# A change to a kernel

A Trainium2 kernel in raw Bass. Each change is traced through the code before it is run; then its result is given, and at the end why.

## The inputs

From the reference program:

~~~python
kernel_name = 'mk_xattn_ffn_d1_seqx_r4_41db5a'
~~~

The reference program's inputs, by name, type and shape:

~~~text
x: float32 [8, 256, 256]
ctx_1024: float32 [8, 120, 256]
mask_SxS2_bk1: bool [256, 120]
mask_BxS2_bf0: bool [8, 120]
L0_xattn_Wq: float32 [256, 256]
L0_xattn_bq: float32 [256]
L0_xattn_Wk: float32 [256, 256]
L0_xattn_bk: float32 [256]
L0_xattn_Wv: float32 [256, 256]
L0_xattn_bv: float32 [256]
L0_xattn_Wo: float32 [256, 256]
L0_xattn_bo: float32 [256]
L0_ffn_router_w: float32 [256, 8]
L0_ffn_router_b: float32 [8]
L0_ffn_expert_w: float32 [8, 256, 256]
L0_ffn_expert_b: float32 [8, 256]
~~~

## The kernel

This version passes the check below. Parts that the changes do not touch are left out, as marked.

~~~python
from contextlib import ExitStack
import concourse.bass as bass
from concourse import mybir
F32 = mybir.dt.float32
F32R = mybir.dt.float32r
BF16 = mybir.dt.bfloat16
U8 = mybir.dt.uint8
U32 = mybir.dt.uint32
I32 = mybir.dt.int32
ALU = mybir.AluOpType
ACT = mybir.ActivationFunctionType
AX_X = mybir.AxisListType.X
P = 128
BIG = float(2 ** 100)
EPS = 1e-5
def xattn_moe_kernel(nc, x, ctx_in, masks_in, Wq, Wk, Wv, Wo, bq_bk, bv, bo,
                     router_w, router_b, expert_w, expert_b, out):
    B, T, D = x.shape
    S = ctx_in.shape[3]
    E = router_w.shape[1]
    H = 16
    DK = D // H
    SCALE = 1.0 / float(DK) ** 0.5
    KC = D // P
    TH = T // P
    G = 4
    NQ = H // G
    NP = TH * 2
    NF = 8
    NT = B * TH
    M0 = 8
    FB = (0, 5, B)
    NSP = [(FB[p + 1] - FB[p]) * TH for p in range(2)]
    NBP = [n + E - 1 for n in NSP]
    NB = sum(NBP)
    HR = 20
    CW = D + 4
    C_GATE, C_ID, C_MEAN, C_DEV = D, D + 1, D + 2, D + 3
    NS = max(NSP)
    CAPR = P + NS * P
    U0 = CAPR // P
    es = ExitStack()
    bias_d = nc.dram_tensor("expert_bias_parts", [2, E, D], F32).ap()
    rows_d = [nc.dram_tensor(f"rows_by_expert_{p}", [E * CAPR, CW], F32).ap() for p in range(2)]
    out_rows = out.rearrange("b t d -> (b t) d")
    with es:
        def sb(name, shape, dt=F32):
            return es.enter_context(nc.sbuf_tensor(name, shape, dt))
        def sem(name):
            return es.enter_context(nc.semaphore(name))
        identf = sb("identf", [P, P])
        identb = sb("identb", [P, P], BF16)
        idm = sb("idm", [P, S], BF16)
        sel = sb("sel", [P, M0, S], BF16)
        ind8 = sb("ind8", [P, 8])
        ind = sb("ind", [P, 2])
        iota8 = sb("iota8", [P, E])
        mhalf = sb("mhalf", [P, TH])
        w_nat = sb("w_nat", [P, 4, KC, D])
        ew = sb("ew", [P, KC, E, D])
        r_nat = sb("r_nat", [P, KC, E])
        bqk = sb("bqk", [P, 2, KC])
        bv_b = sb("bv_b", [P, D])
        bo_b = sb("bo_b", [P, D])
        rb_b = sb("rb_b", [P, E])
        eb = sb("eb", [E, D])
        am8 = sb("am8", [P, T + B], U8)
        amf = sb("amf", [P, T], BF16)
        kpf = sb("kpf", [P, B])
        xr = sb("xr", [P, NT, CW])
        ctxs = sb("ctxs", [P, B, KC, S])
        st1 = sb("st1", [P, TH, 6])
        mv1 = sb("mv1", [P, TH, 2])
        rs1 = sb("rs1", [P, TH])
        ve1 = sb("ve1", [P, TH])
        xn = sb("xn", [P, TH, D])
        xT = sb("xT", [P, KC, T])
        qH = sb("qH", [P, 3, KC, T], F32R)
        qL = sb("qL", [P, 3, KC, T], F32R)
        kH = sb("kH", [P, KC, S], F32R)
        kL = sb("kL", [P, 2, KC, S])
        kbH = sb("kbH", [P, 3, KC, 2, S], F32R)
        kbL = sb("kbL", [P, 3, KC, 2, S], F32R)
        va = sb("va", [S, 3, H, 2, DK])
        nm = sb("nm", [P, 2, TH, KC, M0], BF16)
        tT = sb("tT", [P, B, KC, T], BF16)
        mg = sb("mg", [P, TH])
        mr = sb("mr", [P, TH])
        nanf = sb("nanf", [P, 2, TH])
        pr = sb("pr", [S, 2 * NP // 2, KC, T])
        ou = sb("ou", [P, H // G, T])
        rd = sb("rd", [P, TH, H])
        on = sb("on", [P, TH, D])
        oT = sb("oT", [P, KC, T])
        st2 = sb("st2", [P, TH, 6])
        rs2 = sb("rs2", [P, NT])
        nb2 = sb("nb2", [P, NT])
        ve2 = sb("ve2", [P, TH])
        hT = sb("hT", [P, KC, T])
        utri = sb("utri", [P, P], BF16)
        onesb = sb("onesb", [P, P], BF16)
        bo3 = sb("bo3", [P, D], BF16)
        bor = sb("bor", [P, 2, D])
        tri8 = sb("tri8", [P, E, E])
        j128 = sb("j128", [P, E, NS])
        jblk = sb("jblk", [P, NBP[0]])
        jrow = sb("jrow", [P, NBP[0]])
        zer = sb("zer", [P, CW])
        oh = sb("oh", [P, NT, E], BF16)
        cum = sb("cum", [P, NT + 2, E], BF16)
        tot = sb("tot", [P, E])
        cmpn = sb("cmpn", [P, E, NS])
        nblk = sb("nblk", [P, E])
        trin = sb("trin", [P, E, E])
        endb = sb("endb", [P, E])
        first = sb("first", [P, E])
        rk = sb("rk", [P, TH, E])
        slot = sb("slot", [P, NT], U32)
        done = sb("done", [P, NBP[0], E + 1])
        mine = sb("mine", [P, NBP[0], E])
        place = sb("place", [P, NBP[0], E])
        bef = sb("bef", [P, NBP[0]])
        be = sb("be", [P, 2, 20], I32)
        ra = sb("ra", [P, 2, 20], I32)
        hb = sb("hb", [P, HR, CW])
        ob = sb("ob", [P, HR, D])
        ebs = sb("ebs", [E, 2, D], F32R)
        ebp = sb("ebp", [P, E, D], F32R)
        oner = sb("oner", [P, P], F32R)
        warm = sb("warm", [P, 512], BF16)
        bT = sb("bT", [P, 3, KC, P])
        lg = sb("lg", [P, TH, E])
        mx8 = sb("mx8", [P, TH, 8])
        ix8 = sb("ix8", [P, TH, 8], U32)
        ixf = sb("ixf", [P, TH])
        lc = sb("lc", [P, TH, E])
        le = sb("le", [P, TH, E])
        sm = sb("sm", [P, TH])
        ps = [es.enter_context(nc.psum_tensor(f"ps{i}", [P, 512], F32)) for i in range(8)]
        TR, PJ, OV = ps[0], ps[1], ps[7]
        SC = ps[2:6]
        RT = ps[6]
        RTk = RT[:, :].rearrange("p (k t) -> p k t", k=KC)
        TRk = TR[:, :].rearrange("p (k t) -> p k t", k=KC)
        PJk = PJ[:, :].rearrange("p (k t) -> p k t", k=KC)
        OVg = OV[:, :].rearrange("p (g t) -> p g t", g=2)
        def tile_row(r):
            return slice(32 * r, 32 * r + 32)
        NCONST = 12
        NLATE = 12
        S_ = {}
        def s(name):
            if name not in S_:
                S_[name] = sem(name)
            return S_[name]
        for n in ("d_w0 d_w1 d_w2 d_w3 d_e d_bqk d_mk d_bv d_bias d_z0 d_z1 d_c0 d_c1 d_sc0 d_sc1 d_ebs d_ebp "
                  "c_pool c_late c_ebp c_warm c_dve a_T a_mk a_kbH a_kbL "
                  "g_r1 g_r2 p_xT p_q p_k p_v p_st p_pv p_mx p_T p_ot p_on p_op p_hT p_lg "
                  "a_tT a_xT a_qH a_kH a_exp a_oT a_hT a_hn a_le "
                  "v_ve1 v_xn v_qL v_kL v_va v_mx v_on v_x1 v_ve2 v_nb v_lc v_oh "
                  "a_ov g_bo p_rk v_slot v_be a_eb v_eb p_bT a_bT a_ob p_by v_by "
                  "dve").split() + [f"d_x{b}" for b in range(B)] + [f"d_hb{i}" for i in range(HR)] + [f"d_o{i}" for i in range(HR)]:
            s(n)
        block = es.enter_context(nc.Block())
        ITER = range(-1, B)
        def phase(b):
            return int(b >= FB[1])
        def phase_of_block(j):
            return int(j >= NBP[0])
        def place_in_cum(t):
            return t + phase(t // TH)
        def hidden_bank(b):
            return PJk if B - 3 <= b < B - 1 else TRk
        TURN = [SC[0][:, 0:D], SC[1][:, 0:D]]
        PROD = [SC[2][:, 0:D], SC[3][:, 0:D], OV[:, 0:D]]
        def tiles(b):
            return slice(TH * b, TH * b + TH)
        @block.sync
        def _(sp):
            def load(b):
                sp.dma_start(xr[:, tiles(b), 0:D], x[b].rearrange("(h p) d -> p h d", p=P)).then_inc(s(f"d_x{b}"), 16)
            load(0)
            sp.dma_start(ctxs[:, 0, :, :], ctx_in[:, 0, :, :]).then_inc(s("d_c0"), 16)
            sp.dma_start(bqk[:, :, :], bq_bk).then_inc(s("d_bqk"), 16)
            sp.dma_start(am8[:, :], masks_in).then_inc(s("d_mk"), 16)
            load(1)
            sp.dma_start(bv_b[:, :], bv.partition_broadcast(P)).then_inc(s("d_bv"), 16)
            sp.dma_start(rb_b[:, :], router_b.partition_broadcast(P)).then_inc(s("d_bias"), 16)
            sp.dma_start(eb[:, :], expert_b).then_inc(s("d_bias"), 16)
            sp.dma_start(r_nat[:, :, :], router_w.rearrange("(k p) e -> p k e", p=P)).then_inc(s("d_bias"), 16)
            for n in range(3):
                sp.dma_start(bo_b[32 * n:32 * n + 1, :], bo.rearrange("(o d) -> o d", o=1)).then_inc(s("d_bias"), 16)
            sp.wait_ge(s("d_w2"), 16)
            for b in range(2, B):
                load(b)
            for k in range(KC):
                sp.dma_start(ew[:, k, :, :], expert_w.rearrange("e (k p) d -> k p e d", p=P)[k]).then_inc(s("d_e"), 16)
            sp.wait_ge(s("c_dve"), 3)
            zeros = zer[:, :].unsqueeze(1).to_broadcast([P, E, CW])
            sp.dma_start(rows_d[0].rearrange("(e r) d -> r e d", e=E)[0:P], zeros).then_inc(s("d_z0"), 16)
            sp.wait_ge(s("a_eb"), 1)
            sp.wait_ge(s("v_eb"), 1)
            sp.dma_start(bias_d.rearrange("n e d -> e n d"), ebs[:, :, :].bitcast(F32)).then_inc(s("d_ebs"), 16)
            sp.wait_ge(s("d_ebs"), 16)
            sp.wait_ge(s("c_ebp"), 2 + E // 2)
            for n in range(2):
                sp.dma_start(ebp[n:n + 1, :, :].bitcast(F32), bias_d[n:n + 1]).then_inc(s("d_ebp"), 16)
            sp.dma_start(rows_d[1].rearrange("(e r) d -> r e d", e=E)[0:P], zeros).then_inc(s("d_z1"), 16)
            rows = {}
            def load_addresses(p, n):
                some = range(n, min(n + 4, NBP[p]))
                _, values = nc.values_load_multi_w_load_instructions(
                    ra[0:1, p, some.start:some.stop], (mybir.EngineType.SP,), min_val=0, max_val=E * CAPR - P,
                    skip_runtime_bounds_check_because="a block starts at most CAPR - P rows into its expert's range")
                rows.update(zip(some, values))
            def load_block(j):
                p = phase_of_block(j)
                n = j - NBP[0] * p
                if n % 4 == 0 and n:
                    load_addresses(p, n)
                if j >= HR:
                    sp.wait_ge(s(f"d_o{j % HR}"), 16 * (j // HR))
                sp.dma_start(hb[:, j % HR, :], rows_d[p][bass.ds(rows[n], P), :]).then_inc(s(f"d_hb{j % HR}"), 16)
            for p in range(2):
                sp.wait_ge(s("v_be"), 2 * p + 1)
                load_addresses(p, 0)
                sp.wait_ge(s(f"d_z{p}"), 16)
                sp.wait_ge(s(f"d_sc{p}"), 16 * NSP[p])
                for j in range(NBP[p]):
                    load_block(NBP[0] * p + j)
            for i in range(HR):
                sp.wait_ge(s(f"d_o{i}"), 16 * len([j for j in range(NB) if j % HR == i]))
        @block.gpsimd
        def _(pool):
            c = s("c_pool")
            pool.memset(identf[:, :], 0.0).then_inc(c, 1)
            pool.memset(identb[:, :], 0.0).then_inc(c, 1)
            pool.memset(idm[:, :], 0.0).then_inc(c, 1)
            pool.memset(ind8[:, :], 1.0).then_inc(c, 1)
            pool.memset(mhalf[:, :], -0.5).then_inc(c, 1)
            pool.wait_ge(c, 5)
            for m in (identf, identb):
                pool.affine_select(out=m[:, :], in_=m[:, :], compare_op=ALU.not_equal, fill=1.0,
                                   base=0, pattern=[[-1, P]], channel_multiplier=1).then_inc(c, 1)
            pool.affine_select(out=idm[:, :], in_=idm[:, :], compare_op=ALU.not_equal, fill=1.0,
                               base=-M0, pattern=[[-1, S]], channel_multiplier=1).then_inc(c, 1)
            pool.affine_select(out=ind8[:, :], in_=ind8[:, :], compare_op=ALU.is_ge, fill=0.0,
                               base=0, pattern=[[-DK, 8]], channel_multiplier=1).then_inc(c, 1)
            pool.wait_ge(c, 9)
            pool.tensor_copy(sel[:, :, :], idm[:, :].unsqueeze(1).to_broadcast([P, M0, S])).then_inc(c, 1)
            pool.affine_select(out=ind8[:, :], in_=ind8[:, :], compare_op=ALU.is_ge, fill=0.0,
                               base=DK - 1, pattern=[[DK, 8]], channel_multiplier=-1).then_inc(c, 1)
            pool.wait_ge(c, 10)
            pool.affine_select(out=sel[:, :, :], in_=sel[:, :, :], compare_op=ALU.not_equal, fill=1.0,
                               base=0, pattern=[[-1, M0], [0, S]], channel_multiplier=1).then_inc(c, 1)
            def late_constants():
                n = s("c_late")
                pool.iota(iota8[:, :], pattern=[[1, E]], base=0, channel_multiplier=0,
                          allow_small_or_imprecise_dtypes=True).then_inc(n, 1)
                pool.memset(utri[:, :], 1.0).then_inc(n, 1)
                pool.memset(tri8[:, :, :], 1.0).then_inc(n, 1)
                pool.memset(onesb[:, :], 1.0).then_inc(n, 1)
                pool.iota(j128[:, :, :], pattern=[[CAPR, E], [P, NS]], base=P, channel_multiplier=0,
                          allow_small_or_imprecise_dtypes=True).then_inc(n, 1)
                pool.iota(jrow[:, :], pattern=[[P, NBP[0]]], base=0, channel_multiplier=0,
                          allow_small_or_imprecise_dtypes=True).then_inc(n, 1)
                pool.iota(jblk[:, :], pattern=[[1, NBP[0]]], base=0, channel_multiplier=0,
                          allow_small_or_imprecise_dtypes=True).then_inc(n, 1)
                for p in range(2):
                    pool.iota(cum[:, TH * FB[p] + p, :], pattern=[[U0, E]], base=1, channel_multiplier=0,
                              allow_small_or_imprecise_dtypes=True).then_inc(n, 1)
                pool.iota(xr[:, :, C_ID].bitcast(I32), pattern=[[P, NT]], base=0, channel_multiplier=1).then_inc(n, 1)
                pool.wait_ge(n, NLATE - 2)
                pool.affine_select(out=utri[:, :], in_=utri[:, :], compare_op=ALU.is_gt, fill=0.0,
                                   base=0, pattern=[[1, P]], channel_multiplier=-1).then_inc(n, 1)
                pool.affine_select(out=tri8[:, :, :], in_=tri8[:, :, :], compare_op=ALU.is_ge, fill=0.0,
                                   base=0, pattern=[[1, E], [-1, E]], channel_multiplier=0).then_inc(n, 1)
            def bias_operands():
                n = s("c_ebp")
                pool.memset(oner[:, :].bitcast(F32), 0.0).then_inc(n, 1)
                for e in range(0, E, 2):
                    pool.memset(ebp[:, e:e + 2, :].bitcast(F32), 0.0).then_inc(n, 1)
                pool.wait_ge(n, 1)
                pool.memset(oner[0:2, :].bitcast(F32), 1.0).then_inc(n, 1)
            def rsqrt1(b):
                pool.wait_ge(s("v_ve1"), b + 1)
                if b >= 1:
                    pool.wait_ge(s("v_xn"), b)
                pool.tensor_tensor(rs1[:, :], ve1[:, :], mhalf[:, :], ALU.pow).then_inc(s("g_r1"), 1)
            def output_bias():
                n = s("g_bo")
                pool.wait_ge(s("d_bias"), 16 * 6)
                pool.memset(bo3[:, :], 0.0).then_inc(n, 1)
                pool.wait_ge(n, 1)
                pool.tensor_copy(bo3[0:1, :], bo_b[0:1, :]).then_inc(n, 1)
                pool.tensor_copy(bo3[32:33, :], bo_b[32:33, :]).then_inc(n, 1)
                pool.tensor_copy(bo3[64:65, :], bo_b[64:65, :]).then_inc(n, 1)
                pool.wait_ge(n, 4)
                pool.tensor_tensor(bor[32:33, 0, :], bo_b[32:33, :], bo3[32:33, :], ALU.subtract).then_inc(n, 1)
                pool.tensor_tensor(bor[64:65, 0, :], bo_b[64:65, :], bo3[64:65, :], ALU.subtract).then_inc(n, 1)
                pool.wait_ge(n, 6)
                pool.tensor_copy(bo3[32:33, :], bor[32:33, 0, :]).then_inc(n, 1)
                pool.tensor_copy(bo3[64:65, :], bor[64:65, 0, :]).then_inc(n, 1)
                pool.wait_ge(n, 8)
                pool.tensor_tensor(bor[64:65, 1, :], bor[64:65, 0, :], bo3[64:65, :], ALU.subtract).then_inc(n, 1)
                pool.wait_ge(n, 9)
                pool.tensor_copy(bo3[64:65, :], bor[64:65, 1, :]).then_inc(n, 1)
                pool.wait_ge(n, 10)
            def rsqrt2(b):
                pool.wait_ge(s("v_ve2"), b + 1)
                pool.tensor_tensor(rs2[:, tiles(b)], ve2[:, :], mhalf[:, :], ALU.pow).then_inc(s("g_r2"), 1)
            def scatter(b):
                p = phase(b)
                if b == FB[p]:
                    pool.wait_ge(s(f"d_z{p}"), 16)
                    pool.wait_ge(s("c_late"), NLATE)
                pool.wait_ge(s("v_slot"), b + 1)
                for t in range(TH * b, TH * b + TH):
                    pool.indirect_dma_start(rows_d[p], bass.IndirectOffsetOnAxis(ap=slot[:, t:t + 1], axis=0),
                                            xr[:, t, :], None).then_inc(s(f"d_sc{p}"), 16)
            def store_block(j):
                pool.wait_ge(s("v_by"), j + 1)
                pool.indirect_dma_start(out_rows, bass.IndirectOffsetOnAxis(
                    ap=hb[:, j % HR, C_ID:C_ID + 1].bitcast(U32), axis=0), ob[:, j % HR, :], None,
                    bounds_check=B * T - 1, oob_is_err=False).then_inc(s(f"d_o{j % HR}"), 16)
            rsqrt1(0)
            rsqrt1(1)
            for i in ITER:
                A, C = i + 2, i - 1
                if i == -1:
                    late_constants()
                if 0 <= i - 3:
                    scatter(i - 3)
                if A + 1 < B:
                    rsqrt1(A + 1)
                if i == -1:
                    output_bias()
                if i == 1:
                    bias_operands()
                if 0 <= C < B:
                    rsqrt2(C)
            scatter(B - 3)
            store_block(0)
            rsqrt2(B - 1)
            for j in range(1, 4):
                store_block(j)
            scatter(B - 2)
            store_block(4)
            scatter(B - 1)
            for j in range(5, NB):
                store_block(j)
        RT_LG = RT[:, 256:256 + TH * E].rearrange("p (h e) -> p h e", h=TH)
        RT_RK = RT[:, 272:272 + TH * E].rearrange("p (h e) -> p h e", h=TH)
        RT_TOT = RT[:, 288:288 + E]
        RTb = RT[:, 0:KC * T // 2].bitcast(BF16).rearrange("p (c t) -> p c t", c=KC)
        @block.tensor
        def _(pe):
            def three(out_ap, l, r):
                n = 0
                for k in range(KC):
                    for a, c in ((l[0], r[0]), (l[0], r[1]), (l[1], r[0])):
                        n += 1
                        t = pe.matmul(out_ap, a(k), c(k), start=(n == 1), stop=(n == 3 * KC))
                return t
            def turn4(bank, src):
                for k in range(KC):
                    for h in range(TH):
                        t = pe.transpose(bank[:, k, h * P:(h + 1) * P], src(h, k), identf[:, :])
                return t
            def full(out_ap, l, r):
                for k in range(KC):
                    t = pe.matmul(out_ap, l(k), r(k), start=(k == 0), stop=(k == KC - 1))
                return t
            def a_keys(b):
                if b == 0:
                    pe.wait_ge(s("d_w1"), 16)
                pe.wait_ge(s("d_c1") if b else s("d_c0"), 16)
                for m in range(KC):
                    t = full(TR[:, m * S:(m + 1) * S], lambda k: w_nat[:, 1, k, m * P:(m + 1) * P],
                             lambda k: ctxs[:, b, k, :])
                t.then_inc(s("p_k"), 1)
            def a_values(b):
                if b == 0:
                    pe.wait_ge(s("d_w2"), 16)
                read("v_kL", b)
                full(TR[0:S, 0:D], lambda k: ctxs[:, b, k, :], lambda k: w_nat[:, 2, k, :]).then_inc(s("p_v"), 1)
            def a_x_turn(b):
                pe.wait_ge(s("v_xn"), b + 1)
                turn4(PJk, lambda h, k: xn[:, h, k * P:(k + 1) * P]).then_inc(s("p_xT"), 1)
            def a_queries(b):
                pe.wait_ge(s("a_xT"), b + 1)
                if b == 0:
                    pe.wait_ge(s("d_w0"), 16)
                for m in range(KC):
                    t = full(PJk[:, m, :], lambda k: w_nat[:, 0, k, m * P:(m + 1) * P], lambda k: xT[:, k, :])
                t.then_inc(s("p_q"), 1)
            def mx(b, h):
                if h == 0:
                    pe.wait_ge(s("a_kbH"), b + 1)
                    pe.wait_ge(s("a_tT"), b + 1)
                    pe.wait_ge(s("a_qH"), KC * (b + 1))
                for r in range(NP):
                    if b >= 1:
                        pe.wait_ge(s("a_exp"), 2 * NP * (b - 1) + NP * h + r + 1)
                    elif h == 1:
                        pe.wait_ge(s("v_mx"), r + 1)
                    pe.matmul(SC[r][:, 0:G * S], tT[:, b, 0, h * P:(h + 1) * P],
                              idm[:, :].unsqueeze(1).to_broadcast([P, G, S]), start=True, stop=False)
                for c in range(KC):
                    for r in range(NP):
                        t = pe.matmul(SC[r][:, c * 2 * S:(c + 1) * 2 * S], qH[tile_row(r), b % 3, c, h * P:(h + 1) * P],
                                      kbH[tile_row(r), b % 3, c, :, :], start=False, stop=(c == KC - 1))
                        if c == KC - 1:
                            t.then_inc(s("p_mx"), 1)
            def turn_max(b):
                pe.wait_ge(s("v_mx"), 2 * NP * (b + 1))
                for c in range(KC):
                    for h in range(TH):
                        t = pe.transpose(RTb[0:M0, c, h * P:(h + 1) * P], nm[:, b % 2, h, c, :], identb[:, :])
                t.then_inc(s("p_T"), 1)
            def st(b, e):
                if e == 0:
                    pe.wait_ge(s("a_T"), b + 1)
                    pe.wait_ge(s("a_kbL"), b + 1)
                    pe.wait_ge(s("v_qL"), b + 1)
                for r in range(NP):
                    if e == 1 and b + 1 < B:
                        pe.wait_ge(s("v_mx"), 2 * NP * (b + 1) + r + 1)
                    elif e == 1:
                        pe.wait_ge(s("a_exp"), 2 * NP * b + r + 1)
                    pe.matmul(SC[r][0:S, :], sel[:, 2 * r + e, :], tT[:, b, :, :], start=True, stop=False)
                for c in range(KC):
                    for n3, (kb, q) in enumerate(((kbH, qH), (kbL, qH), (kbH, qL))):
                        for r in range(NP):
                            t = pe.matmul(SC[r][0:S, c * T:(c + 1) * T], kb[tile_row(r), b % 3, c, e, :],
                                          q[tile_row(r), b % 3, c, :], start=False, stop=(c == KC - 1 and n3 == 2))
                            if c == KC - 1 and n3 == 2:
                                t.then_inc(s("p_st"), 1)
            def pv(b, g):
                pe.wait_ge(s("a_exp"), 2 * (NQ * b + g) + 2)
                pe.wait_ge(s("v_va"), b + 1)
                if g % 2 == 0 and NQ * b + g:
                    pe.wait_ge(s("a_ov"), 2 * b + g // 2)
                for j in range(G):
                    t = pe.matmul(OVg[32 * j:32 * j + 32, g % 2, :], va[:, b % 3, G * g + j, :, :],
                                  pr[:, 2 * (g % 2) + j // 2, j % 2, :], start=True, stop=True)
                t.then_inc(s("p_pv"), 1)
            def c_out_turn(b):
                pe.wait_ge(s("a_ov"), 2 * b + 2)
                for h, bank in ((1, PJ), (0, TR)):
                    if h == 0:
                        read("v_va", b + 3)
                    else:
                        read("v_x1", b - 1)
                        read("v_qL", b + 2)
                    for g in range(H // G):
                        t = pe.transpose(bank[:, g * P:(g + 1) * P], ou[:, g, h * P:(h + 1) * P], identf[:, :])
                    t.then_inc(s("p_ot"), 1)
            def c_norm_turn(b):
                pe.wait_ge(s("v_on"), TH * (b + 1))
                turn4(TRk, lambda h, k: on[:, h, k * P:(k + 1) * P]).then_inc(s("p_on"), 1)
            def c_project(b):
                pe.wait_ge(s("a_oT"), b + 1)
                if b == 0:
                    pe.wait_ge(s("d_w3"), 16)
                    pe.wait_ge(s("c_late"), NLATE)
                    pe.wait_ge(s("g_bo"), 10)
                for h in range(TH):
                    pe.matmul(PJk[:, h, :], onesb[:, :], bo3[:, :], start=True, stop=False)
                    for k in range(KC):
                        t = pe.matmul(PJk[:, h, :], oT[:, k, h * P:(h + 1) * P], w_nat[:, 3, k, :],
                                      start=False, stop=(k == KC - 1))
                t.then_inc(s("p_op"), 1)
            def c_hidden_turn(b):
                pe.wait_ge(s("a_hn"), b + 1)
                turn4(hidden_bank(b), lambda h, k: xr[:, TH * b + h, k * P:(k + 1) * P]).then_inc(s("p_hT"), 1)
            def c_logits(b):
                pe.wait_ge(s("a_hT"), b + 1)
                if b == 0:
                    pe.wait_ge(s("d_bias"), 16 * 6)
                if b >= 1:
                    pe.wait_ge(s("v_lc"), b)
                    pe.wait_ge(s("v_slot"), b)
                if b == FB[1]:
                    pe.wait_ge(s("v_be"), 2)
                for h in range(TH):
                    t = full(RT_LG[:, h, :], lambda k: hT[:, k, h * P:(h + 1) * P], lambda k: r_nat[:, k, :])
                t.then_inc(s("p_lg"), 1)
            def r_ranks(b):
                pe.wait_ge(s("v_oh"), b + 1)
                if b >= 1:
                    pe.wait_ge(s("v_slot"), b)
                for h in range(TH):
                    t = TH * b + h
                    pe.matmul(RT_RK[:, h, :], utri[:, :], oh[:, t, :], start=True, stop=False)
                    m = pe.matmul(RT_RK[:, h, :], onesb[:, :], cum[:, place_in_cum(t), :], start=False, stop=True)
                if b + 1 in FB:
                    m = pe.matmul(RT_TOT, onesb[:, :], cum[:, place_in_cum(t) + 1, :], start=True, stop=True)
                m.then_inc(s("p_rk"), 1)
# ... lines 500 to 537 left out
            def read(name, b, per=1):
                if 0 <= b < B:
                    pe.wait_ge(s(name), per * (b + 1))
            def keep_warm(n, bank=SC[3]):
                for _ in range(n):
                    pe.matmul(bank[:, :], warm[:, 0:P], warm[:, :], start=True, stop=True)
# ... lines 544 to 552 left out
            for i in ITER:
                A, M, C, R = i + 2, i + 1, i - 1, i - 2
# ... lines 555 to 652 left out
        def _(act):
            def block_copy(m):
                act.wait_ge(s("p_bT"), m + 1)
                if m >= 3:
                    act.wait_ge(s("p_by"), m - 2)
                act.activation(bT[:, m % 3, :, :], TURN[m % 2], ACT.Copy).then_inc(s("a_bT"), 1)
            def block_residual(m):
                if m >= HR:
                    act.wait_ge(s(f"d_o{m % HR}"), 16 * (m // HR))
                row = hb[:, m % HR, :]
                act.activation(ob[:, m % HR, :], row[:, 0:D], ACT.Identity, scale=row[:, C_DEV:C_DEV + 1],
                               bias=row[:, C_MEAN:C_MEAN + 1]).then_inc(s("a_ob"), 1)
            def block_step(j):
                if j < NB:
                    block_copy(j)
                if j >= 1:
                    block_residual(j - 1)
            def exp(b, e):
                for r in range(NP):
                    act.wait_ge(s("p_st"), 2 * NP * b + NP * e + r + 1)
                    if b or e:
                        act.wait_ge(s("p_pv"), NQ * b + 2 * e - 1 + r // 2)
                    act.activation(pr[:, r, :, :], SC[r][0:S, :], ACT.Exp, scale=SCALE).then_inc(s("a_exp"), 1)
            def out_copy(b, half):
                act.wait_ge(s("p_pv"), 4 * b + 2 * half + 2)
                if b >= 1:
                    act.wait_ge(s("p_ot"), TH * b)
                act.activation(ou[:, 2 * half:2 * half + 2, :], OVg, ACT.Copy).then_inc(s("a_ov"), 1)
            def keys_high(b):
                act.wait_ge(s("p_k"), b + 1)
                if b >= 1:
                    act.wait_ge(s("v_kL"), b)
                    act.wait_ge(s("a_kbH"), b)
                for m in range(KC):
                    act.activation(kH[:, m, :], TR[:, m * S:(m + 1) * S], ACT.Identity,
                                   bias=bqk[:, 1, m:m + 1]).then_inc(s("a_kH"), 1)
            def x_high(b):
                act.wait_ge(s("p_xT"), b + 1)
                if b >= 1:
                    act.wait_ge(s("p_q"), b)
                act.activation(xT[:, :, :], PJ[:, :], ACT.Copy).then_inc(s("a_xT"), 1)
            def queries_high(b):
                act.wait_ge(s("p_q"), b + 1)
                for m in range(KC):
                    act.activation(qH[:, b % 3, m, :], PJk[:, m, :], ACT.Identity,
                                   bias=bqk[:, 0, m:m + 1]).then_inc(s("a_qH"), 1)
            def gate_exp(b):
                act.wait_ge(s("v_lc"), b + 1)
                act.activation(le[:, :, :], lc[:, :, :], ACT.Exp).then_inc(s("a_le"), 1)
            def norm_high(b):
                act.wait_ge(s("p_on"), b + 1)
                if b >= 1:
                    act.wait_ge(s("p_op"), b)
                act.activation(oT[:, :, :], TR[:, :], ACT.Copy).then_inc(s("a_oT"), 1)
            def hidden_high(b):
                act.wait_ge(s("p_hT"), b + 1)
                if b >= 1:
                    act.wait_ge(s("p_lg"), b)
                act.activation(hT[:, :, :], hidden_bank(b), ACT.Copy).then_inc(s("a_hT"), 1)
            def max_copy(b):
                act.wait_ge(s("p_T"), b + 1)
                act.activation(tT[0:M0, b, :, :], RTb[0:M0], ACT.Copy).then_inc(s("a_T"), 1)
            def hidden(b):
                act.wait_ge(s("v_nb"), b + 1)
                for h in range(TH):
                    t = TH * b + h
                    a = act.activation(xr[:, t, 0:D], xr[:, t, 0:D], ACT.Identity, scale=rs2[:, t:t + 1],
                                       bias=nb2[:, t:t + 1])
                a.then_inc(s("a_hn"), 1)
            def masks():
                act.wait_ge(s("d_mk"), 16)
                act.activation(amf[:, :], am8[:, 0:T], ACT.Copy, scale=-BIG).then_inc(s("a_mk"), 1)
                act.activation(kpf[:, :], am8[:, T:T + B], ACT.Copy, scale=-BIG).then_inc(s("a_mk"), 1)
                act.wait_ge(s("a_mk"), 2)
                mask_table(0)
            def mask_table(b):
                act.activation(tT[:, b, :, :], amf[:, :].unsqueeze(1).to_broadcast([P, KC, T]), ACT.Identity,
                               bias=kpf[:, b:b + 1]).then_inc(s("a_tT"), 1)
            def keys_masked_high(b):
                act.wait_ge(s("a_kH"), KC * (b + 1))
                if b >= 3:
                    act.wait_ge(s("p_st"), 2 * NQ * (b - 2))
                if b == 0:
                    act.wait_ge(s("c_dve"), 5)
                for e in range(2):
                    a = act.activation(kbH[:, b % 3, :, e, :], kH[:, :, :].bitcast(F32), ACT.Copy, scale=ind[:, e:e + 1])
                a.then_inc(s("a_kbH"), 1)
            def keys_masked_low(b):
                act.wait_ge(s("v_kL"), b + 1)
                for e in range(2):
                    a = act.activation(kbL[:, b % 3, :, e, :], kL[:, b % 2, :, :], ACT.Copy, scale=ind[:, e:e + 1])
                a.then_inc(s("a_kbL"), 1)
            def split_expert_bias():
                act.wait_ge(s("d_bias"), 16 * 6)
                act.activation(ebs[:, 0, :], eb[:, :], ACT.Copy).then_inc(s("a_eb"), 1)
# ... lines 748 to 763 left out
            for i in ITER:
                A, M, C, R = i + 2, i + 1, i - 1, i - 2
# ... lines 766 to 834 left out
        def _(v):
            cnt = [0]
            def link(ins):
                cnt[0] += 1
                ins.then_inc(s("dve"), 1)
                v.wait_ge(s("dve"), cnt[0])
# ... lines 841 to 846 left out
            def ln_stats(b, stt, mvt, vet, name):
                for h in range(TH):
                    i = v.bn_stats(stt[:, h, :], xr[:, TH * b + h, 0:D])
                link(i)
                for h in range(TH):
                    i = v.bn_aggr(mvt[:, h, :], stt[:, h, :])
                link(i)
                v.tensor_scalar(vet[:, :], mvt[:, :, 1], EPS, None, ALU.add).then_inc(s(name), 1)
            def ln1_stats(b):
                v.wait_ge(s(f"d_x{b}"), 16)
                if b >= 1:
                    v.wait_ge(s("g_r1"), b)
                    v.wait_ge(s("v_xn"), b)
                ln_stats(b, st1, mv1, ve1, "v_ve1")
            def ln1_apply(b):
                v.wait_ge(s("g_r1"), b + 1)
                if b >= 1:
                    v.wait_ge(s("p_xT"), b)
                for h in range(TH):
                    i = v.tensor_scalar(xn[:, h, :], xr[:, TH * b + h, 0:D], mv1[:, h, 0:1], rs1[:, h:h + 1],
                                        ALU.subtract, ALU.mult)
                i.then_inc(s("v_xn"), 1)
            def keys_low(bn):
                v.wait_ge(s("a_kH"), KC * (bn + 1))
                if bn >= 2:
                    v.wait_ge(s("a_kbL"), bn - 1)
                for m in range(KC):
                    i = v.scalar_tensor_tensor(out=kL[:, bn % 2, m, :], in0=TR[:, m * S:(m + 1) * S],
                                               scalar=bqk[:, 1, m:m + 1], in1=kH[:, m, :].bitcast(F32),
                                               op0=ALU.add, op1=ALU.subtract)
                i.then_inc(s("v_kL"), 1)
            def values(bn):
                v.wait_ge(s("p_v"), bn + 1)
                if bn >= 3:
                    v.wait_ge(s("p_pv"), NQ * (bn - 2))
                v.tensor_tensor(va[:, bn % 3, :, 0, :], TR[0:S, 0:D].rearrange("p (h d) -> p h d", h=H),
                                bv_b[0:S, :].rearrange("p (h d) -> p h d", h=H), ALU.add).then_inc(s("v_va"), 1)
            def empty_rows(b):
                v.wait_ge(s("v_mx"), 2 * NP * (b + 1))
                link(v.tensor_scalar(mg[:, :], nm[:, b % 2, :, 0, 0], BIG / 2, None, ALU.is_lt))
                link(v.reciprocal(mr[:, :], mg[:, :]))
                link(v.tensor_tensor(nanf[:, b % 2, :], mg[:, :], mr[:, :], ALU.mult))
            def queries_low(bn):
                pn = bn % 3
                v.wait_ge(s("a_qH"), KC * (bn + 1))
                if bn >= 3:
                    v.wait_ge(s("p_st"), 2 * NQ * (bn - 2))
                for m in range(KC):
                    i = v.scalar_tensor_tensor(out=qL[:, pn, m, :], in0=PJk[:, m, :], scalar=bqk[:, 0, m:m + 1],
                                               in1=qH[:, pn, m, :].bitcast(F32), op0=ALU.add, op1=ALU.subtract)
                i.then_inc(s("v_qL"), 1)
# ... lines 898 to 910 left out
            def route_choice(b):
# ... lines 912 to 922 left out
                link(v.tensor_reduce(sm[:, :], le[:, :, :], AX_X, ALU.add))
                v.reciprocal(xr[:, tiles(b), C_GATE], sm[:, :])
            def slots(b):
                v.wait_ge(s("p_rk"), b + 1)
                link(v.tensor_tensor(rk[:, :, :], RT_RK, oh[:, tiles(b), :], ALU.mult))
                v.tensor_reduce(slot[:, tiles(b)], rk[:, :, :], AX_X, ALU.max).then_inc(s("v_slot"), 1)
            def block_counts(p):
                if p == 0:
                    v.wait_ge(s("a_T"), B)
                link(v.tensor_copy(tot[:, :], RT_TOT))
                link(v.tensor_tensor(cmpn[:, :, :], tot[:, :].unsqueeze(2).to_broadcast([P, E, NS]), j128[:, :, :], ALU.is_gt))
                link(v.tensor_reduce(nblk[:, :], cmpn[:, :, :], AX_X, ALU.add))
                link(v.tensor_tensor(trin[:, :, :], tri8[:, :, :], nblk[:, :].unsqueeze(1).to_broadcast([P, E, E]), ALU.mult))
                link(v.tensor_reduce(endb[:, :], trin[:, :, :], AX_X, ALU.add))
            def block_rows(p):
                n = NBP[p]
                dn, mn, pl = done[:, 0:n, :], mine[:, 0:n, :], place[:, 0:n, :]
                v.scalar_tensor_tensor(out=first[:, :], in0=endb[:, :], scalar=-float(P), in1=tot[:, :],
                                       op0=ALU.mult, op1=ALU.add)
                link(v.tensor_tensor(dn[:, :, 1:E + 1], endb[:, :].unsqueeze(1).to_broadcast([P, n, E]),
                                     jblk[:, 0:n].unsqueeze(2).to_broadcast([P, n, E]), ALU.is_le))
                v.tensor_tensor(mn, dn[:, :, 0:E], dn[:, :, 1:E + 1], ALU.subtract)
                link(v.tensor_tensor(pl, first[:, :].unsqueeze(1).to_broadcast([P, n, E]),
                                     jrow[:, 0:n].unsqueeze(2).to_broadcast([P, n, E]), ALU.add))
                link(v.tensor_tensor(pl, pl, mn, ALU.mult))
                v.tensor_reduce(ra[:, p, 0:n], pl, AX_X, ALU.max).then_inc(s("v_be"), 1)
            def block_experts(p):
                n = NBP[p]
                link(v.tensor_reduce(bef[:, 0:n], done[:, 0:n, 1:E + 1], AX_X, ALU.add))
                v.tensor_scalar(be[:, p, 0:n], bef[:, 0:n], float(E - 1), None, ALU.min).then_inc(s("v_be"), 1)
            def maxima(b, h):
                if h == 0 and b >= 2:
                    v.wait_ge(s("p_T"), b - 1)
                for r in range(NP):
                    v.wait_ge(s("p_mx"), 2 * NP * b + NP * h + r + 1)
                    v.tensor_reduce(nm[:, b % 2, h, :, 2 * r:2 * r + 2],
                                    SC[r][:, 0:G * S].rearrange("p (c e s) -> p c e s", c=KC, e=2),
                                    AX_X, ALU.max, negate=True).then_inc(s("v_mx"), 1)
            def normalise(b):
                if b >= 1:
                    v.wait_ge(s("p_on"), b)
                o4 = [bank[:, :].rearrange("p (n z d) -> p n z d", n=H, z=2) for bank in (TR, PJ)]
                for n, h in enumerate((1, 0)):
                    v.wait_ge(s("p_ot"), TH * b + n + 1)
                    link(v.reciprocal(rd[:, h, :], o4[h][:, :, 1, 0]))
                    v.scalar_tensor_tensor(out=on[:, h, :].rearrange("p (n d) -> p n d", n=H), in0=o4[h][:, :, 0, :],
                                           scalar=nanf[:, b % 2, h:h + 1],
                                           in1=rd[:, h, :].unsqueeze(2).to_broadcast([P, H, DK]),
                                           op0=ALU.mult, op1=ALU.mult).then_inc(s("v_on"), 1)
            def residual(b):
                v.wait_ge(s("p_op"), b + 1)
                v.tensor_tensor(xr[:, tiles(b), 0:D], xr[:, tiles(b), 0:D], PJk, ALU.add).then_inc(s("v_x1"), 1)
                v.wait_ge(s("v_x1"), b + 1)
                if b >= 1:
                    v.wait_ge(s("v_nb"), b)
                ln_stats(b, st2, xr[:, tiles(b), C_MEAN:C_MEAN + 2], ve2, "v_ve2")
            def hidden_offset(b):
                v.wait_ge(s("g_r2"), b + 1)
                v.tensor_tensor(xr[:, tiles(b), C_DEV], ve2[:, :], rs2[:, tiles(b)], ALU.mult)
                v.scalar_tensor_tensor(out=nb2[:, tiles(b)], in0=xr[:, tiles(b), C_MEAN], scalar=-1.0, in1=rs2[:, tiles(b)],
                                       op0=ALU.mult, op1=ALU.mult).then_inc(s("v_nb"), 1)
            def block_out(m):
                v.wait_ge(s("p_by"), m + 1)
                v.wait_ge(s("a_ob"), m + 1)
                v.scalar_tensor_tensor(out=ob[:, m % HR, :], in0=PROD[m % 3], scalar=hb[:, m % HR, C_GATE:C_GATE + 1],
                                       in1=ob[:, m % HR, :], op0=ALU.mult, op1=ALU.add).then_inc(s("v_by"), 1)
            def block_step(j):
                if j >= 2:
                    block_out(j - 2)
# ... lines 992 to 1002 left out
            for i in ITER:
                A, M, C, R = i + 2, i + 1, i - 1, i - 2
                isA, isM, isS, isC, isR = (0 <= n < B for n in (A, M, i, C, R))
                for f in range(NF):
# ... lines 1007 to 1032 left out
                    if f == 5:
                        if isR and i < B - 1:
                            if R == 0:
                                v.wait_ge(s("c_late"), NLATE)
                            route_logits(R)
                        if A + 1 < B:
# ... lines 1039 to 1089 left out
_OUTS = [((8, 256, 256), 'float32')]
def _tiles(a):
    return a.reshape(a.shape[0] // P, P, -1).transpose(1, 0, 2)
def _layouts(np, inputs):
    i = {n.replace("L0_xattn_", "").replace("L0_ffn_", ""): np.asarray(a) for n, a in inputs.items()}
    D, H = i["Wq"].shape[0], 16
    DK = D // H
# ... lines 1097 to 1099 left out
    B, S = ctx.shape[1:]
# ... lines 1101 to 1110 left out
def kernel(**inputs):
# ... lines 1112 to 1117 left out
    for name, a in _layouts(_np, inputs).items():
        a = _np.ascontiguousarray(a)
        arrays[f"in_{name}_dram"] = a
        args.append(nc.dram_tensor(f"in_{name}_dram", a.shape, _mybir.dt.from_np(a.dtype), kind="ExternalInput").ap())
    for i, (shape, dtype) in enumerate(_OUTS):
        dt = _mybir.dt.from_np(_np.dtype(dtype))
        args.append(nc.dram_tensor(f"out_{i}_dram", shape, dt, kind="ExternalOutput").ap())
# ... lines 1125 to 1128 left out
~~~

## The check

Each version is built for the chip and then run in the instruction-level simulator with its race detector on. The run must end, and the outputs must be finite and agree with the reference within bounds. A version can fail by a data race, a semaphore race, a deadlock, NaN or inf, wrong values, a read of memory that it has not written, or a refusal by the build. The simulator fills memory that was never written with NaN and refuses most reads of bytes that still belong to an earlier tile.

## Change 1, to the kernel above

~~~diff
--- before.py
+++ after.py
@@ -34,7 +34,7 @@
     NBP = [n + E - 1 for n in NSP]
     NB = sum(NBP)
     HR = 20
-    CW = D + 4
+    CW = D + 16
     C_GATE, C_ID, C_MEAN, C_DEV = D, D + 1, D + 2, D + 3
     NS = max(NSP)
     CAPR = P + NS * P
@@ -147,7 +147,7 @@
         def tile_row(r):
             return slice(32 * r, 32 * r + 32)
         NCONST = 12
-        NLATE = 12
+        NLATE = 13
         S_ = {}
         def s(name):
             if name not in S_:
@@ -270,6 +270,7 @@
                     pool.iota(cum[:, TH * FB[p] + p, :], pattern=[[U0, E]], base=1, channel_multiplier=0,
                               allow_small_or_imprecise_dtypes=True).then_inc(n, 1)
                 pool.iota(xr[:, :, C_ID].bitcast(I32), pattern=[[P, NT]], base=0, channel_multiplier=1).then_inc(n, 1)
+                pool.memset(xr[:, :, D + 4:CW], 0.0).then_inc(n, 1)
                 pool.wait_ge(n, NLATE - 2)
                 pool.affine_select(out=utri[:, :], in_=utri[:, :], compare_op=ALU.is_gt, fill=0.0,
                                    base=0, pattern=[[1, P]], channel_multiplier=-1).then_inc(n, 1)
~~~

### Trace

1. The diff, hunk by hunk.
- Hunk 1: `CW` goes from D+4 = 260 to D+16 = 272. It sizes `xr`, `hb`, `zer`, `rows_d` and the broadcast `zeros`. `C_GATE..C_DEV` stay at 256..259.
- Hunk 2: `NLATE` goes from 12 to 13, the target of every `c_late` wait outside `late_constants`.
- Hunk 3: a new Pool `memset(xr[:, :, D + 4:CW], 0.0)` in `late_constants`, with +1 on `c_late`.

2. Shapes. `_OUTS` gives B=8, T=256, D=256, so TH=2, KC=2, NT=16. `NBP[0] = 10 + E - 1` must fit the 20 columns of `ra`; `iota8`, `tri8` and the 16-column gap between `RT_LG` (256) and `RT_RK` (272) give E=8. Then NSP=[10,6], NBP=[17,13], NB=30, CAPR=128+10·128=1408.

3. Does the count on `c_late` match? Increments before the inner wait: `iota8`, `utri`, `tri8`, `onesb`, `j128`, `jrow`, `jblk` (7), two `cum` iotas (9), the `C_ID` iota (10), the new memset (11). `pool.wait_ge(n, NLATE - 2)` is now 11, all eleven, so both `affine_select`s still follow the memsets of `utri` and `tri8`. They bring the total to 13. The waits in `scatter`, `c_project(0)` and the vector loop at `R == 0` ask for 13, the full count, which no subset of increments reaches. Any left-out wait written with `NLATE` moves with it.

4. Does the memset overlap another writer of `xr`? It covers columns 260..271 of all 16 tiles. The loads write `xr[:, tiles(b), 0:D]`; `hidden` and `residual` write 0:D; `ln_stats` writes `C_MEAN:C_MEAN + 2` (258, 259); `route_choice` writes 256; `hidden_offset` writes 259. The bytes are disjoint. Its Pool neighbour, the iota, writes column 257 only, and neither reads the other's output. The Trainium skill's "GPSIMD Engine Reference" warns that consecutive Pool instructions are no barrier between cores; that concerns a read of the preceding output, and the memset reads nothing.

5. Legality of the operand: fp32 SBUF, 128 partitions on dim 0, access [16 tiles, step 272][12, step 1], last element 15·272+271 = 4351, inside the 4352-element row. Start byte 1040 is 4-aligned.

6. Who reads the new columns of `xr`? Only `scatter`, through `xr[:, t, :]`. The first call, `scatter(0)` at i=3, has `b == FB[0]` and executes `pool.wait_ge(s("c_late"), NLATE)` before the DMA. `late_constants` ran at i=-1, and its own wait for 11 already covers the memset. `scatter(3)` and the last, `scatter(7)`, come later on the same queue, behind that wait. The read sees written zeros.

7. The wider rows in DRAM. `rows_d[p]` is [11264, 272]; the scatter source row is 272 wide, matching. Offsets in `slot` and `ra` are built from `CAPR`, `P` and `U0`, in row units along axis 0, so `CW` does not enter them; `max_val=E * CAPR - P` is unchanged. `load_block` copies [128, 272] into `hb[:, j % HR, :]`. Block 0 uses slot 0, block 20 waits for `d_o0` ≥ 16, block 29 uses slot 9 after `d_o9` ≥ 16. Every row that a scatter or the zero DMA writes is written across all 272 columns, so the set of written rows is the same and no partial row arises. Readers of `hb` use `0:D`, `C_ID`, `C_GATE`, `C_MEAN`, `C_DEV`, all below 260.

8. Is `zer` written over its new width? The SP reads `zer[:, :]` after `c_dve` ≥ 3. The line that fills `zer` is left out, so its extent is not settled here. The declaration is `[P, CW]`, the read is whole-tile, and no printed line names 260 as a literal.

9. Space. Growth per partition: `xr` 16·48 = 768, `hb` 20·48 = 960, `zer` 48; 1776 bytes. The kernel is large, so a sum follows, with S=128 as the upper case suggested by `SC[r][:, 0:G * S]` filling at most 512 columns. Bytes: `w_nat` 8192, `ew` 16384, `xr` 17408, `ctxs` 8192, `qH`+`qL` 12288, `kbH`+`kbL` 12288, `kH`+`kL` 3072, `va` 6144, `tT` 8192, `pr` 8192, `ou` 4096, `xn`/`xT`/`on`/`oT`/`hT` 10240, `hb` 21760, `ob` 20480, `ebp` 8192, `ebs` 2048, `bT` 3072, `sel` 2048, `bor` 2048, three bias rows 3072, `zer` 1088, `warm` 1024: 179,520. The small tensors add roughly 9,000, about 184 KiB, against the ≈208 KiB usable that the Trainium skill's "SBUF — State Buffer" gives. Over 20 KiB remain.

10. Weighing. No printed line yields a fault. The semaphore totals agree at 11 and 13, PSUM is untouched, and the arithmetic is unchanged. The riskiest new access is the scatter's read of `xr` columns 260..271, closed by `pool.wait_ge(s("c_late"), NLATE)`. The residual doubt is the unseen fill of `zer`. The version should pass.

Verdict before the run: it passes the check (chance of passing: 91 in 100).

### Result

The version passed the check. It also gave the right result on a Trainium2 chip.

## Why change 1 passed

A near version read memory that it had not written, or went out of bounds:

~~~text
RuntimeError: Attempt to read data for sbuf tensor xr (id: 25) accessed memory that's partially uninitialized
~~~

From that version to this one:

~~~diff
--- before.py
+++ after.py
@@ -148,5 +148,5 @@
             return slice(32 * r, 32 * r + 32)
         NCONST = 12
-        NLATE = 12
+        NLATE = 13
         S_ = {}
         def s(name):
@@ -271,4 +271,5 @@
                               allow_small_or_imprecise_dtypes=True).then_inc(n, 1)
                 pool.iota(xr[:, :, C_ID].bitcast(I32), pattern=[[P, NT]], base=0, channel_multiplier=1).then_inc(n, 1)
+                pool.memset(xr[:, :, D + 4:CW], 0.0).then_inc(n, 1)
                 pool.wait_ge(n, NLATE - 2)
                 pool.affine_select(out=utri[:, :], in_=utri[:, :], compare_op=ALU.is_gt, fill=0.0,
~~~

The risk lay in `scatter`, which sends whole rows, `xr[:, t, :]`. With `CW = D + 16` a row has 272 columns. The loads, `hidden` and `residual` write `0:D`, and `C_GATE`, `C_ID`, `C_MEAN` and `C_DEV` fill 256..259. The only printed writer of 260..271 is `pool.memset(xr[:, :, D + 4:CW], 0.0).then_inc(n, 1)`.

`NLATE = 13` keeps the waits at full count. Eleven increments precede `pool.wait_ge(n, NLATE - 2)`, the two `affine_select`s bring `c_late` to 13, and `scatter` waits `pool.wait_ge(s("c_late"), NLATE)` before its first DMA.

The near version differs only in lacking the memset and holding `NLATE = 12`. It stopped on "sbuf tensor xr (id: 25) accessed memory that's partially uninitialized". The message names no instruction; the reader is likely the `indirect_dma_start` in `scatter`, the only printed read of `xr` past column 259.

The rule comes from the message: this read was refused because part of its bytes had never been written, although no printed line computes with the padding. At `CW = D + 4` the row ended at column 259, so there was no padding. The near version on a chip, and the memset with `NLATE = 12`: not run.

The trace in hindsight. Step 6 decided it: it found `scatter` as the reader of columns 260..271 and closed that read with the wait for 13, counted in step 3. 

Step 8 rested on the left-out fill of `zer`; the pass shows that the 272-wide read of `zer` met written bytes. Step 7's list of `hb` readers covered printed lines only, and step 3 assumed that left-out waits use `NLATE`; the run raised nothing there. Step 2 inferred E=8 and step 9 took S=128 as a guess; the build accepted the space.

To carry over. When a packed row such as `CW` is widened with padding, list each DMA that moves the whole row and check that the new columns have a writer ordered before it. When that writer increments a counted semaphore such as `c_late`, recount every wait on it.
